# A change to a kernel

A Trainium2 kernel in Tile for eight cores. Each change is traced through the code before it is run; then its result is given, and at the end why.

## The inputs

From the reference program:

~~~python
kernel_name = 'mk_xattn_ffn_d1_seqx_r4_429465'
~~~

The reference program's inputs, by name, type and shape, before any split over the cores:

~~~text
x: bfloat16 [32, 256, 256]
ctx_1024: bfloat16 [32, 256, 256]
L0_xattn_wq: bfloat16 [256, 256]
L0_xattn_bq: bfloat16 [256]
L0_xattn_wk: bfloat16 [256, 256]
L0_xattn_bk: bfloat16 [256]
L0_xattn_wv: bfloat16 [256, 256]
L0_xattn_bv: bfloat16 [256]
L0_xattn_wo: bfloat16 [256, 256]
L0_xattn_bo: bfloat16 [256]
L0_ffn_Wg: bfloat16 [8, 256]
L0_ffn_W1: bfloat16 [8, 512, 256]
L0_ffn_b1: bfloat16 [8, 512]
L0_ffn_A1: bfloat16 [8, 16, 256]
L0_ffn_B1: bfloat16 [8, 512, 16]
L0_ffn_W2: bfloat16 [8, 256, 512]
L0_ffn_b2: bfloat16 [8, 256]
L0_ffn_A2: bfloat16 [8, 16, 512]
L0_ffn_B2: bfloat16 [8, 256, 16]
L0_ffn_W3: bfloat16 [8, 512, 256]
L0_ffn_b3: bfloat16 [8, 512]
L0_ffn_A3: bfloat16 [8, 16, 256]
L0_ffn_B3: bfloat16 [8, 512, 16]
~~~

## The kernel

This version passes the check below. Parts that the changes do not touch are left out, as marked.

~~~python
import numpy as np
import concourse.bass as bass
import concourse.tile as tile
from concourse import mybir
from contextlib import ExitStack
BF = mybir.dt.bfloat16
FP = mybir.dt.float16
F32 = mybir.dt.float32
I32 = mybir.dt.int32
U32 = mybir.dt.uint32
ALU = mybir.AluOpType
ACTF = mybir.ActivationFunctionType
AX = mybir.AxisListType.X
G8 = ("core_a", "core_b", "hbm")
GROUPS = [list(range(8))]
SAFE_BOUND = 70.0
def input_shard_spec():
    spec = {"x": (G8, None, None), "ctx_1024": (G8, None, None)}
    for n in ("W1", "A1", "B1", "W2", "A2", "B2", "W3", "A3", "B3"):
        spec["L0_ffn_" + n] = (G8, None, None)
    for n in ("b1", "b3"):
        spec["L0_ffn_" + n] = (G8, None)
    return spec
def make_consts():
    c = np.zeros((128, 416), np.float32)
    c[:, 0:128] = np.eye(128)
    c[16::32, 128] = 1.0
    for h in range(4):
        c[32 * h:32 * h + 16, 129 + h] = 1.0
        c[32 * h:32 * h + 32, 408 + h] = 1.0
    c[:, 133:261] = np.triu(np.ones((128, 128)), 1)
    c[:, 264:272] = np.arange(8)
    c[0:8, 272:280] = np.triu(np.ones((8, 8)), 1)
    c[0:8, 280:288] = np.triu(np.ones((8, 8)), 0)
    c[:, 288:408] = np.repeat(np.arange(15), 8)
    return c
def kernel(tc, ins, outs):
    nc = tc.nc
    xin, cin = ins["x"], ins["ctx_1024"]
    A = {k[len("L0_xattn_"):]: v for k, v in ins.items() if k.startswith("L0_xattn_")}
    M = {k[len("L0_ffn_"):]: v for k, v in ins.items() if k.startswith("L0_ffn_")}
    out = outs[0]
    NB = 4
    NT = 15
    const_d = nc.inline_tensor(make_consts(), name="const_c")
    es = ExitStack()
    with es:
        cp = es.enter_context(tc.sbuf_pool(name="const", bufs=1))
        wp = es.enter_context(tc.sbuf_pool(name="wall", bufs=1))
        ld_cm = tc.sbuf_pool(name="ld", bufs=1)
        ld = ld_cm.__enter__()
        wqT = cp.tile([128, 2, 16, 32], FP, name="wqT")
        wkT = cp.tile([128, 2, 16, 32], BF, name="wkT")
        va = cp.tile([128, NB, 2, 16, 17], BF, name="va")
        warm = ld.tile([128, 512], BF, name="warm")
        nc.vector.memset(warm[:], 0.0)
        nc.vector.memset(wkT[:], 0.0)
        nc.vector.memset(wqT[:], 0.0)
        nc.vector.memset(va[:, :, :, :, 16:17], 1.0)
        cst = cp.tile([128, 416], F32, name="cst")
        x_sb = cp.tile([128, 8, 256], BF, name="x_sb")
        c_sb = ld.tile([128, 8, 256], BF, name="c_sb")
        wn = {k: ld.tile([128, 2, 256], BF, name="n_" + k) for k in ("wq", "wk", "wv", "wo")}
        xr = xin.rearrange("b (i p) d -> p (b i) d", p=128)
        cr = cin.rearrange("b (i p) d -> p (b i) d", p=128)
        bqc = ld.tile([128, 2], BF, name="bqc")
        nc.sync.dma_start(out=x_sb[:, 0:4, :], in_=xr[:, 0:4, :])
        nc.scalar.dma_start(out=cst[:], in_=const_d[:, :])
        nc.gpsimd.dma_start(out=bqc[:], in_=A["bq"].rearrange("(c p) -> p c", p=128))
        nc.sync.dma_start(out=wn["wk"][:], in_=A["wk"].rearrange("(c p) d -> p c d", p=128))
        nc.scalar.dma_start(out=c_sb[:, 0:4, :], in_=cr[:, 0:4, :])
        nc.sync.dma_start(out=wn["wq"][:], in_=A["wq"].rearrange("(c p) d -> p c d", p=128))
        nc.sync.dma_start(out=wn["wv"][:], in_=A["wv"].rearrange("(c p) d -> p c d", p=128))
        nc.sync.dma_start(out=c_sb[:, 4:8, :], in_=cr[:, 4:8, :])
        nc.sync.dma_start(out=x_sb[:, 4:8, :], in_=xr[:, 4:8, :])
        bvc = cp.tile([128, 2], BF, name="bvc")
        nc.gpsimd.dma_start(out=bvc[:], in_=A["bv"].rearrange("(c p) -> p c", p=128))
        bor = cp.tile([1, 256], BF, name="bor")
        nc.gpsimd.dma_start(out=bor[:], in_=A["bo"].rearrange("(o d) -> o d", o=1))
        wgn = cp.tile([8, 256], BF, name="wgn")
        nc.gpsimd.dma_start(out=wgn[:], in_=M["Wg"][:, :])
        w1n = ld.tile([128, 4, 256], BF, name="w1n")
        w3n = ld.tile([128, 4, 256], BF, name="w3n")
        w2n = ld.tile([128, 2, 512], BF, name="w2n")
        nc.sync.dma_start(out=wn["wo"][:], in_=A["wo"].rearrange("(c p) d -> p c d", p=128))
        nc.sync.dma_start(out=w1n[:], in_=M["W1"].rearrange("e (c p) d -> p (e c) d", p=128))
        nc.sync.dma_start(out=w3n[:], in_=M["W3"].rearrange("e (c p) d -> p (e c) d", p=128))
        nc.sync.dma_start(out=w2n[:], in_=M["W2"].rearrange("e (c p) h -> p (e c) h", p=128))
        bn = {}
        for k, n in (("B1", 4), ("B3", 4), ("B2", 2)):
            bn[k] = ld.tile([128, n, 16], BF, name="n_" + k)
            nc.sync.dma_start(out=bn[k][:], in_=M[k].rearrange("e (c p) r -> p (e c) r", p=128))
        an = {}
        for k in ("A1", "A3"):
            an[k] = ld.tile([16, 256], BF, name="n_" + k)
            nc.sync.dma_start(out=an[k][:], in_=M[k].rearrange("e r d -> (e r) d"))
        an["A2"] = ld.tile([16, 512], BF, name="n_A2")
        nc.sync.dma_start(out=an["A2"][:], in_=M["A2"].rearrange("e r h -> (e r) h"))
        bcol = {}
        for k in ("b1", "b3"):
            bcol[k] = ld.tile([128, 4], BF, name="n_" + k)
            nc.sync.dma_start(out=bcol[k][:], in_=M[k].rearrange("e (c p) -> p (e c)", p=128))
        b2n = cp.tile([8, 256], BF, name="b2n")
        nc.sync.dma_start(out=b2n[:], in_=M["b2"][:, :])
        zd = [tc.dram_tile([NT * 128, 256], FP, name="zd%d" % h) for h in range(2)]
        yd = [tc.dram_tile([NT * 128, 256], BF, name="yd%d" % h) for h in range(2)]
        zero = cp.tile([128, 256], FP, name="zero")
        nc.vector.memset(zero[:], 0.0)
        for h in range(2):
            nc.sync.dma_start(out=zd[h][:].rearrange("(t p) d -> p t d", p=128),
                              in_=zero[:].unsqueeze(1).to_broadcast([128, NT, 256]))
        idf = cst[:, 0:128]
        kaug = cst[:, 128:129]
        hmask = cst[:, 408:412]
        blk = cp.tile([128, 4], BF, name="blk")
        nc.vector.tensor_copy(blk[:], cst[:, 129:133])
        idb = cp.tile([128, 128], BF, name="idb")
        idh = cp.tile([128, 128], FP, name="idh")
        onesr = cp.tile([1, 128], BF, name="onesr")
        neghalf = cp.tile([128, 8], F32, name="neghalf")
        nc.gpsimd.memset(onesr[:], 1.0)
        nc.gpsimd.memset(neghalf[:], -0.5)
        nc.vector.tensor_copy(idh[:], idf)
        nc.vector.tensor_copy(idb[:], idf)
        wvT = cp.tile([128, 2, 256], BF, name="wvT")
        woT = cp.tile([128, 2, 256], BF, name="woT")
        wgT = cp.tile([128, 2, 8], FP, name="wgT")
        bop = cp.tile([128, 256], F32, name="bop")
        wall = wp.tile([128, 8, 3072], FP, name="wall")
        wmine = wp.tile([128, 3072], FP, name="wmine")
        qT = cp.tile([128, NB, 4, 256], FP, name="qT")
        kT = cp.tile([128, NB, 4, 256], FP, name="kT")
        xres = cp.tile([128, 8, 256], F32, name="xres")
        x2 = cp.tile([128, 8, 256], F32, name="x2")
        z = cp.tile([128, 8, 256], FP, name="z")
        gates = cp.tile([128, 8, 8], F32, name="gates")
        wts = cp.tile([128, 8, 2], F32, name="wts")
        pos = cp.tile([128, 8, 2], U32, name="pos")
        triub = cp.tile([128, 128], BF, name="triub")
        onesb = cp.tile([128, 128], BF, name="onesb")
        trib = cp.tile([8, 16], BF, name="trib")
        nc.gpsimd.memset(onesb[:], 1.0)
        nc.vector.tensor_copy(triub[:], cst[:, 133:261])
        nc.vector.tensor_copy(trib[:], cst[0:8, 272:288])
        iota8 = cst[:, 264:272]
        def ln_stats(wk, src, nm):
            st = wk.tile([128, 2, 6], F32, name="st" + nm, tag="st")
            mv = wk.tile([128, 2, 2], F32, name="mv" + nm, tag="mv")
            for i in range(2):
                nc.vector.bn_stats(st[:, i, :], src[:, i, :])
            for i in range(2):
                nc.vector.bn_aggr(mv[:, i, :], st[:, i, :])
            rs = wk.tile([128, 2], F32, name="rs" + nm, tag="rs")
            nc.gpsimd.tensor_scalar(rs[:], mv[:, :, 1], 1e-5, None, ALU.add)
            nc.gpsimd.tensor_tensor(rs[:], rs[:], neghalf[:, 0:2], ALU.pow)
            return mv, rs
        def ln_norm(src, dst, mv, rs):
            for i in range(2):
                nc.vector.tensor_scalar(dst[:, i, :], src[:, i, :], mv[:, i, 0:1], rs[:, i:i + 1], ALU.subtract, ALU.mult)
            nc.vector.memset(dst[:, :, 255:256], 1.0)
        safe = cp.tile([1, 1], I32, name="safe")
        with tc.psum_pool(name="p0", bufs=1) as pp, tc.sbuf_pool(name="s0", bufs=2) as wk, tc.manual_schedule():
            wps = pp.tile([128, 512], F32, name="wps", tag="nq", bufs=1)
            for _ in range(9):
                nc.tensor.matmul(wps[:], lhsT=warm[:, 0:128], rhs=warm[:], start=True, stop=True)
            wqf = ld.tile([128, 2, 256], FP, name="wqf")
            wql = cp.tile([128, 2], F32, name="wql")
            def wtrans(k, dst, src, dt, idn):
                t_ps = pp.tile([128, 2, 256], dt, name="t_ps", tag="t", bufs=2)
                for dc in range(2):
                    for oc in range(2):
                        nc.tensor.transpose(t_ps[:, dc, oc * 128:(oc + 1) * 128], src[:, oc, dc * 128:(dc + 1) * 128], idn[:])
                if k in ("wq", "wk"):
                    for dc in range(2):
                        o_ = dst[:, dc, :, 0:16]
                        i_ = t_ps[:, dc, :].rearrange("p (h r) -> p h r", r=16)
                        if k == "wk":
                            nc.scalar.copy(o_, i_)
                        else:
                            nc.vector.tensor_scalar(o_, i_, 0.25, None, ALU.mult)
                else:
                    nc.vector.tensor_copy(dst[:], t_ps[:])
            xv = [x_sb[:, 2 * b:2 * b + 2, :] for b in range(NB)]
            lns, xns, xnTs, cTs = {}, {}, {}, {}
            def d_stats(b):
                lns[b] = ln_stats(wk, xv[b], "a")
            def d_norm(b):
                xns[b] = wk.tile([128, 2, 256], FP, name="xn")
                ln_norm(xv[b], xns[b], *lns[b])
            def trans_c(b):
                cb = c_sb[:, 2 * b:2 * b + 2, :]
                cTs[b] = wk.tile([128, 2, 256], BF, name="cT")
                t2 = pp.tile([128, 2, 256], BF, name="t2", tag="t", bufs=2)
                for i in range(2):
                    for dc in range(2):
                        nc.tensor.transpose(t2[:, dc, i * 128:(i + 1) * 128], cb[:, i, dc * 128:(dc + 1) * 128], idb[:])
                nc.scalar.copy(cTs[b][:], t2[:])
            def trans_x(b):
                xnTs[b] = wk.tile([128, 2, 256], FP, name="xnT")
                t1 = pp.tile([128, 2, 256], FP, name="t1", tag="t", bufs=2)
                for i in range(2):
                    for dc in range(2):
                        nc.tensor.transpose(t1[:, dc, i * 128:(i + 1) * 128], xns[b][:, i, dc * 128:(dc + 1) * 128], idh[:])
                nc.vector.tensor_copy(xnTs[b][:], t1[:])
            def proj(b, w_, s_, d_):
                for gp in range(2):
                    pj = pp.tile([128, 2, 256], F32, name="pj", tag="pj", bufs=4)
                    for k in range(2):
                        g = gp * 2 + k
                        for dc in range(2):
                            nc.tensor.matmul(pj[:, k, :],
                                             lhsT=w_[:, dc, 4 * g:4 * g + 4, :].rearrange("p h r -> p (h r)"),
                                             rhs=s_[:, dc, :], start=(dc == 0), stop=(dc == 1))
                    if d_ is kT:
                        nc.scalar.activation(d_[:, b, 2 * gp:2 * gp + 2, :], pj[:], ACTF.Identity, bias=kaug)
                    else:
                        nc.scalar.copy(d_[:, b, 2 * gp:2 * gp + 2, :], pj[:])
            def proj_v(b):
                pv = pp.tile([128, 2, 256], F32, name="pv", tag="pj", bufs=4)
                for tt in range(2):
                    for dc in range(2):
                        nc.tensor.matmul(pv[:, tt, :], lhsT=cTs[b][:, dc, tt * 128:(tt + 1) * 128], rhs=wvT[:, dc, :],
                                         start=(dc == 0), stop=(dc == 1))
                nc.vector.tensor_copy(va[:, b, :, :, 0:16], pv[:].rearrange("p t (h r) -> p t h r", r=16))
            nsq = pp.tile([128, 2, NB, 2, 16], F32, name="nsq", tag="nq", bufs=1)
            sqs = {}
            def square(b, j):
                t = (qT, kT)[j]
                sqs[b, j] = wk.tile([128, 4, 256], BF, name="sq%d" % j, bufs=NB)
                (nc.gpsimd if j and b < 2 else nc.vector).tensor_tensor(sqs[b, j][:], t[:, b], t[:, b], ALU.mult)
            def norms(b, j):
                for s in range(2):
                    for g in range(4):
                        nc.tensor.matmul(nsq[:, j, b, s, 4 * g:4 * g + 4], lhsT=sqs[b, j][:, g, s * 128:(s + 1) * 128],
                                         rhs=blk[:], start=True, stop=True)
            bts = {}
            def w_fold(wi, wk_, bk_, ak_):
                wf = wk.tile([128, 4, 256], FP, name="wf%d" % wi, bufs=1)
                lastc = wk.tile([128, 4], F32, name="lc%d" % wi, bufs=1)
                nc.gpsimd.tensor_copy(lastc[:], wk_[:, :, 255])
                for c in range(4):
                    nc.gpsimd.tensor_scalar(wf[:, c, :], wk_[:, c, :], lastc[:, c:c + 1], None, ALU.subtract)
                nc.gpsimd.tensor_copy(wf[:, :, 255], bcol[bk_][:])
                af = wk.tile([16, 256], FP, name="af%d" % wi, bufs=1)
                al = wk.tile([16, 1], F32, name="al%d" % wi, bufs=1)
                nc.gpsimd.tensor_copy(al[:], an[ak_][:, 255:256])
                nc.gpsimd.tensor_scalar(af[:], an[ak_][:], al[:, 0:1], None, ALU.subtract)
                bts[wi] = (wf, af)
            def w_prep(wi, Bk_):
                bt_ps = pp.tile([16, 512], BF, name="btp", tag="t", bufs=2)
                for c in range(4):
                    nc.tensor.transpose(bt_ps[:, c * 128:(c + 1) * 128], bn[Bk_][:, c, :], idb[:])
                bt = wk.tile([16, 512], FP, name="bt%d" % wi, bufs=1)
                nc.vector.tensor_copy(bt[:], bt_ps[:])
                bts[wi] += (bt,)
            def w_acc(wi, dc):
                wf, af, bt = bts[wi]
                acc = pp.tile([128, 512], F32, name="acc", tag="pj", bufs=4)
                nc.tensor.matmul(acc[:], lhsT=af[:, dc * 128:(dc + 1) * 128], rhs=bt[:], start=True, stop=False,
                                 skip_group_check=True)
                for c in range(4):
                    nc.tensor.matmul(acc[:, c * 128:(c + 1) * 128], lhsT=wf[:, c, dc * 128:(dc + 1) * 128],
                                     rhs=idh[:], start=False, stop=(c == 3), skip_group_check=True)
                nc.scalar.copy(wmine[:, wi * 1024 + dc * 512: wi * 1024 + (dc + 1) * 512], acc[:])
            def w2_prep():
                bt_ps = pp.tile([16, 256], BF, name="btp2", tag="t", bufs=2)
                for c in range(2):
                    nc.tensor.transpose(bt_ps[:, c * 128:(c + 1) * 128], bn["B2"][:, c, :], idb[:])
                bt2 = wk.tile([16, 256], BF, name="bt2", bufs=1)
                nc.vector.tensor_copy(bt2[:], bt_ps[:])
                bts[2] = bt2
            def w2_acc(hp):
                bt2 = bts[2]
                acc = pp.tile([128, 512], F32, name="acc2", tag="pj", bufs=4)
                for k in range(2):
                    hc = hp * 2 + k
                    nc.tensor.matmul(acc[:, k * 256:(k + 1) * 256], lhsT=an["A2"][:, hc * 128:(hc + 1) * 128], rhs=bt2[:],
                                     start=(k == 0), stop=False, skip_group_check=True)
                    for dc in range(2):
                        nc.tensor.matmul(acc[:, k * 256 + dc * 128:k * 256 + (dc + 1) * 128],
                                         lhsT=w2n[:, dc, hc * 128:(hc + 1) * 128], rhs=idb[:],
                                         start=False, stop=(k == 1 and dc == 1), skip_group_check=True)
                nc.scalar.copy(wmine[:, 2048 + hp * 512:2048 + (hp + 1) * 512], acc[:])
            d_stats(0)
            nc.vector.tensor_copy(wql[:], wn["wq"][:, :, 255])
            for c in range(2):
                nc.vector.tensor_scalar(wqf[:, c, :], wn["wq"][:, c, :], wql[:, c:c + 1], None, ALU.subtract)
            nc.vector.tensor_copy(wqf[:, :, 255], bqc[:])
            wtrans("wk", wkT, wn["wk"], BF, idb)
            trans_c(0)
            d_stats(1)
            d_norm(0)
            wtrans("wq", wqT, wqf, FP, idh)
            wtrans("wv", wvT, wn["wv"], BF, idb)
            proj(0, wkT, cTs[0], kT)
            for b in range(NB):
# ... lines 297 to 304 left out
                    d_stats(b + 2)
                square(b, 0)
                if b == 1:
                    w_fold(0, w1n, "b1", "A1")
                if b == 2:
                    w_fold(1, w3n, "b3", "A3")
                if b + 1 < NB:
                    proj(b + 1, wkT, cTs[b + 1], kT)
            for b in range(NB):
                norms(b, 0)
                norms(b, 1)
            nm2 = wk.tile([128, 2], F32, name="nm2")
            nc.vector.reduce_max(nm2[:], nsq[:].rearrange("p j b s h -> p j (b s h)"), axis=AX)
            nt_ = pp.tile([1, 2, 128], F32, name="nt_", tag="acc", bufs=1)
            for j in range(2):
                nc.tensor.matmul(nt_[:, j, :], lhsT=nm2[:, j:j + 1], rhs=idf, start=True, stop=True)
            nm1 = wk.tile([1, 2], F32, name="nm1")
            nc.vector.reduce_max(nm1[:], nt_[:], axis=AX)
            bmx = wk.tile([1, 1], F32, name="bmx")
            nc.vector.tensor_tensor(bmx[:], nm1[:, 0:1], nm1[:, 1:2], ALU.mult)
            nc.vector.tensor_scalar(safe[:], bmx[:], SAFE_BOUND * SAFE_BOUND, None, ALU.is_le)
            w_prep(0, "B1")
            w_prep(1, "B3")
            w2_prep()
            for dc in range(2):
                w_acc(0, dc)
            for dc in range(2):
                w_acc(1, dc)
            for hp in range(2):
                w2_acc(hp)
            wtrans("wo", woT, wn["wo"], BF, idb)
            bvr = wk.tile([128, 2, 128], BF, name="bvr", bufs=1)
            nc.vector.tensor_copy(bvr[:], bvc[:].unsqueeze(2).to_broadcast([128, 2, 128]))
            bo_ps = pp.tile([128, 256], F32, name="bo_ps", tag="acc", bufs=1)
            nc.tensor.matmul(bo_ps[:], lhsT=onesr[:], rhs=bor[:], start=True, stop=False)
            for dc in range(2):
                nc.tensor.matmul(bo_ps[:], lhsT=bvr[:, dc, :], rhs=woT[:, dc, :], start=False, stop=(dc == 1))
            nc.vector.tensor_copy(bop[:], bo_ps[:])
            wgf = wk.tile([8, 256], FP, name="wgf", bufs=1)
            wgl = wk.tile([8, 1], F32, name="wgl", bufs=1)
            nc.vector.tensor_copy(wgl[:], wgn[:, 255:256])
            nc.vector.tensor_scalar(wgf[:], wgn[:], wgl[:, 0:1], None, ALU.subtract)
            g_ps = pp.tile([128, 2, 8], FP, name="g_ps", tag="t", bufs=2)
            for dc in range(2):
                nc.tensor.transpose(g_ps[:, dc, :], wgf[:, dc * 128:(dc + 1) * 128], idh[0:8, 0:8])
            nc.vector.tensor_copy(wgT[:], g_ps[:])
        ld_cm.__exit__(None, None, None)
        sv = nc.values_load(safe[0:1, 0:1], min_val=0, max_val=1)
        with tc.If(sv < 1, preferred_fallthrough_block=False):
            with tc.psum_pool(name="pm", bufs=2) as pp, tc.sbuf_pool(name="sm", bufs=2) as wk:
                for b in range(NB):
                    for sc in range(2):
                        m = wk.tile([128, 4, 4], F32, name="m")
                        for g in range(4):
                            s_ps = pp.tile([128, 4, 512], F32, name="ms", bufs=1)
                            for hh in range(4):
                                nc.tensor.matmul(s_ps[:, hh, 0:256],
                                                 lhsT=qT[32 * hh:32 * hh + 32, b, g, sc * 128:(sc + 1) * 128],
                                                 rhs=kT[32 * hh:32 * hh + 32, b, g, :], start=True, stop=True)
                            nc.vector.reduce_max(m[:, g, :], s_ps[:, :, 0:256], axis=AX)
                        mz = wk.tile([128, 4, 4, 32], FP, name="mz")
                        nc.vector.memset(mz[:], 0.0)
                        nc.vector.tensor_scalar(mz[:, :, :, 16], m[:], -1.0, None, ALU.mult)
                        mt = pp.tile([128, 4, 128], FP, name="mt")
                        for g in range(4):
                            nc.tensor.transpose(mt[:, g, :], mz[:, g, :, :].rearrange("p h r -> p (h r)"), idh[:])
                        q_ = qT[:, b, :, sc * 128:(sc + 1) * 128]
                        nc.vector.tensor_tensor(q_, q_, mt[:], ALU.add)
        oh = cp.tile([128, 8, 2, 8], F32, name="oh")
        mask = cp.tile([128, 8, 8], BF, name="mask")
        rks = cp.tile([128, 8, 8], F32, name="rks")
        texp = [cp.tile([1, NT], I32, name="texp%d" % h) for h in range(2)]
        ntot = [cp.tile([1, 1], I32, name="ntot%d" % h) for h in range(2)]
        scat = [[], []]
        SYNC = mybir.DependencyInfo(mybir.DependencyClass.Sync, mybir.DependencyReason.DATA)
# ... lines 380 to 384 left out
        with tc.psum_pool(name="apsum", bufs=1) as pp, tc.sbuf_pool(name="awork", bufs=2) as wk, tc.manual_schedule():
            todo = {}
            winc.append(cc.remote_dma_broadcast_einops(wall[:], wmine[:], remote_sem=wrecv, repeat="R p f -> S p R f"))
            for b in range(NB):
                nc.gpsimd.tensor_tensor(xres[:, 2 * b:2 * b + 2, :], x_sb[:, 2 * b:2 * b + 2, :],
                                        bop[:].unsqueeze(1).to_broadcast([128, 2, 256]), ALU.add)
            def at(u, f, *a):
                todo.setdefault(u, []).append((f, a))
            st_, gTs = {}, {}
            def p_tr(b):
                oT = wk.tile([128, 2, 256], FP, name="oT")
                t3 = pp.tile([128, 2, 256], FP, name="t3", tag="mm", bufs=2)
                for dc in range(2):
                    for i in range(2):
                        nc.tensor.transpose(t3[:, dc, i * 128:(i + 1) * 128], st_[b][:, i, dc * 128:(dc + 1) * 128], idh[:])
                nc.vector.tensor_copy(oT[:], t3[:])
                st_[b] = oT
            def p_out(b):
                oT = st_[b]
                po = pp.tile([128, 2, 256], F32, name="po", tag="mm", bufs=2)
                for sc in range(2):
                    for dc in range(2):
                        nc.tensor.matmul(po[:, sc, :], lhsT=oT[:, dc, sc * 128:(sc + 1) * 128], rhs=woT[:, dc, :],
                                         start=(dc == 0), stop=(dc == 1))
                x2b = x2[:, 2 * b:2 * b + 2, :]
                nc.vector.tensor_tensor(x2b, po[:], xres[:, 2 * b:2 * b + 2, :], ALU.add)
                zb = z[:, 2 * b:2 * b + 2, :]
                ln_norm(x2b, zb, *ln_stats(wk, x2b, "b"))
            def p_zt(b):
                zb = z[:, 2 * b:2 * b + 2, :]
                zT = wk.tile([128, 2, 256], FP, name="zT")
                t4 = pp.tile([128, 2, 256], FP, name="t4", tag="mm", bufs=2)
                for i in range(2):
                    for dc in range(2):
                        nc.tensor.transpose(t4[:, dc, i * 128:(i + 1) * 128], zb[:, i, dc * 128:(dc + 1) * 128], idh[:])
                nc.vector.tensor_copy(zT[:], t4[:])
                st_[b] = zT
            def p_lg(b):
                zT = st_[b]
                lg = pp.tile([128, 2, 8], F32, name="lg", tag="mm", bufs=2)
# ... lines 425 to 428 left out
                l_sb = wk.tile([128, 2, 8], F32, name="l_sb")
                nc.vector.tensor_copy(l_sb[:], lg[:])
                mx = wk.tile([128, 2, 8], F32, name="mx")
                ix = wk.tile([128, 2, 8], U32, name="ix")
# ... lines 433 to 436 left out
                ixf = wk.tile([128, 2, 2], F32, name="ixf")
                nc.vector.tensor_copy(ixf[:], ix[:, :, 0:2])
                ohb = oh[:, 2 * b:2 * b + 2, :, :]
                nc.vector.tensor_tensor(ohb, iota8.unsqueeze(1).unsqueeze(1).to_broadcast([128, 2, 2, 8]),
                                        ixf[:].unsqueeze(3).to_broadcast([128, 2, 2, 8]), ALU.is_equal)
                nc.vector.tensor_tensor(mask[:, 2 * b:2 * b + 2, :], ohb[:, :, 0, :], ohb[:, :, 1, :], ALU.add)
                dd = wk.tile([128, 2], F32, name="dd")
                nc.vector.tensor_tensor(dd[:], mx[:, :, 0], mx[:, :, 1], ALU.subtract)
                st_[b] = dd
            def p_rank(b):
                dd = st_[b]
                rk = pp.tile([128, 2, 8], F32, name="rk", tag="mm", bufs=2)
                q0 = (b // 2) * 4
                for i in range(2):
                    q = 2 * b + i
                    nc.tensor.matmul(rk[:, i, :], lhsT=triub[:], rhs=mask[:, q, :], start=True, stop=(q == q0))
                    for qq in range(q0, q):
                        nc.tensor.matmul(rk[:, i, :], lhsT=onesb[:], rhs=mask[:, qq, :], start=False, stop=(qq == q - 1))
                nc.vector.tensor_copy(rks[:, 2 * b:2 * b + 2, :], rk[:])
                th = wk.tile([128, 2], F32, name="th")
                nc.scalar.activation(th[:], dd[:], ACTF.Tanh, scale=0.5)
                wb = wts[:, 2 * b:2 * b + 2, :]
                nc.vector.tensor_scalar(wb[:, :, 0], th[:], 0.5, 0.5, ALU.mult, ALU.add)
                nc.vector.tensor_scalar(wb[:, :, 1], th[:], -0.5, 0.5, ALU.mult, ALU.add)
                gp = wk.tile([128, 2, 2, 8], F32, name="gp")
                nc.gpsimd.tensor_tensor(gp[:], oh[:, 2 * b:2 * b + 2], wb.unsqueeze(3).to_broadcast([128, 2, 2, 8]), ALU.mult)
                nc.gpsimd.tensor_tensor(gates[:, 2 * b:2 * b + 2, :], gp[:, :, 0, :], gp[:, :, 1, :], ALU.add)
            def p_b2a(b):
                gT_ps = pp.tile([8, 256], F32, name="gT_ps", tag="mm", bufs=2)
                for i in range(2):
                    nc.tensor.transpose(gT_ps[:, i * 128:(i + 1) * 128], gates[:, 2 * b + i, :], idf)
                gTs[b] = wk.tile([8, 256], BF, name="gT")
                nc.vector.tensor_copy(gTs[b][:], gT_ps[:])
            def p_b2b(b):
                b_ps = pp.tile([128, 2, 256], F32, name="b_ps", tag="mm", bufs=2)
                for i in range(2):
                    nc.tensor.matmul(b_ps[:, i, :], lhsT=gTs[b][:, i * 128:(i + 1) * 128], rhs=b2n[:], start=True, stop=True)
                nc.vector.tensor_tensor(x2[:, 2 * b:2 * b + 2, :], x2[:, 2 * b:2 * b + 2, :], b_ps[:], ALU.add)
            def p_cnt(h):
                cn = pp.tile([8, 1], F32, name="cn", tag="mm", bufs=2)
                for q in range(4):
                    nc.tensor.matmul(cn[:], lhsT=mask[:, 4 * h + q, :], rhs=onesb[:, 0:1], start=(q == 0), stop=(q == 3))
                ni = wk.tile([8, 1], I32, name="ni")
                nc.vector.tensor_scalar(ni[:], cn[:], 127.0, None, ALU.add)
                nc.vector.tensor_scalar(ni[:], ni[:], 7, None, ALU.logical_shift_right)
                nb = wk.tile([8, 128], BF, name="nb")
                nc.vector.tensor_copy(nb[:], ni[:].to_broadcast([8, 128]))
                st_["n", h] = nb
            def p_pos(h):
                nb = st_["n", h]
                bs = pp.tile([128, 16], F32, name="bs", tag="mm", bufs=2)
                nc.tensor.matmul(bs[:], lhsT=nb[:], rhs=trib[:], start=True, stop=True)
                bse = wk.tile([128, 16], F32, name="bse")
                nc.vector.tensor_copy(bse[:], bs[:])
                rb = wk.tile([128, 4, 8], F32, name="rb")
                nc.vector.scalar_tensor_tensor(rb[:], bse[:, 0:8].unsqueeze(1).to_broadcast([128, 4, 8]), 128.0,
                                               rks[:, 4 * h:4 * h + 4, :], ALU.mult, ALU.add)
                pr = wk.tile([128, 4, 2, 8], F32, name="pr")
                nc.vector.tensor_tensor(pr[:], oh[:, 4 * h:4 * h + 4], rb[:].unsqueeze(2).to_broadcast([128, 4, 2, 8]), ALU.mult)
                pf = wk.tile([128, 4, 2], F32, name="pf")
                nc.vector.reduce_sum(pf[:], pr[:], axis=AX)
                nc.vector.tensor_copy(pos[:, 4 * h:4 * h + 4, :], pf[:])
                te = wk.tile([1, NT, 8], F32, name="te")
                nc.vector.tensor_tensor(te[:], bse[0:1, 8:16].unsqueeze(1).to_broadcast([1, NT, 8]),
                                        cst[0:1, 288:408].rearrange("p (t e) -> p t e", e=8), ALU.is_le)
                tf = wk.tile([1, NT], F32, name="tf")
                nc.vector.reduce_sum(tf[:], te[:], axis=AX)
                nc.vector.tensor_scalar(texp[h][:], tf[:], 7.0, None, ALU.min)
                nc.vector.tensor_copy(ntot[h][:], bse[0:1, 15:16])
            def p_scat(h, q):
                for k in range(2):
                    ins_ = nc.gpsimd.indirect_dma_start(
                        out=zd[h][:, :], out_offset=bass.IndirectOffsetOnAxis(ap=pos[:, 4 * h + q, k:k + 1], axis=0),
                        in_=z[:, 4 * h + q, :], in_offset=None)
                    key = "scatter%d" % h
                    tc.declare_no_dep(ins_.ins, group=key, reason="routed rows have slots of their own")
                    tc.add_to_no_dep_group(key, ins_.ins)
                    scat[h].append(ins_.ins)
            for b in range(NB):
                u0 = 8 * b + 8
                d = (0, 1, 5, 6, 7, 8, 9) if b < 3 else (0, 1, 2, 3, 4, 5, 6)
                at(u0 + d[0], p_tr, b)
                at(u0 + d[1], p_out, b)
                at(u0 + d[2], p_zt, b)
                at(u0 + d[3], p_lg, b)
                at(u0 + d[4], p_rank, b)
                if b % 2:
                    at(u0 + d[4], p_cnt, b // 2)
                    at(u0 + d[5], p_pos, b // 2)
                    for q in range(4):
                        at(u0 + d[5], p_scat, b // 2, q)
                at(u0 + d[5], p_b2a, b)
                at(u0 + d[6], p_b2b, b)
            NU = NB * 8
            osbs = {}
            o_ps = {}
            pTs = {}
            qm = wk.tile([128, 2, 4, 4, 256], FP, name="qm", bufs=1)
            def q_mask(b, j):
                nc.vector.tensor_scalar(qm[:, b % 2, j], qT[:, b], hmask[:, j:j + 1], None, ALU.mult)
            for j in range(4):
                q_mask(0, j)
                for b in range(1, NB):
                    at(8 * b - 5 + j, q_mask, b, j)
            def scores(u):
                if True:
                    b, hp = u // 8, u % 8
                    s_ps = pp.tile([128, 2, 2, 256], F32, name="s_ps", tag="s", bufs=2)
                    pT = wk.tile([128, 2, 2, 256], BF, name="pT", tag="pT", bufs=3)
                    pTs[u] = pT
                    g, j0 = hp // 2, 2 * (hp % 2)
                    for tt in range(2):
                        nc.tensor.matmul(s_ps[:, tt], lhsT=kT[:, b, g, tt * 128:(tt + 1) * 128],
                                         rhs=qm[:, b % 2, j0:j0 + 2, g, :], start=True, stop=True)
                    nc.scalar.activation(pT[:], s_ps[:], ACTF.Exp)
            scores(0)
            for u in range(NU):
                if u + 1 < NU:
                    scores(u + 1)
                for v in (u,):
                    b, hp = v // 8, v % 8
                    hq = hp // 4
                    if hp % 4 == 0:
                        o_ps[0] = pp.tile([128, 2, 8, 17], F32, name="o", tag="o", bufs=2)
# ... lines 561 to 567 left out
                    if hp % 4 == 3:
                        if hq == 0:
                            st_[b] = wk.tile([128, 2, 256], FP, name="osb")
                        rc = wk.tile([128, 2, 8], F32, name="rc", tag="rc")
                        nc.vector.reciprocal(rc[:], o_ps[0][:, :, :, 16])
                        nc.vector.tensor_tensor(st_[b][:, :, hq * 128:(hq + 1) * 128].rearrange("p s (h r) -> p s h r", r=16),
                                                o_ps[0][:, :, :, 0:16],
                                                rc[:].unsqueeze(3).to_broadcast([128, 2, 8, 16]), ALU.mult)
                for f, a in todo.get(u, ()):
                    f(*a)
            def load_tiles(h):
                zg = wk.tile([128, NT, 256], FP, name="zg%d" % h, bufs=1)
                for c in range(0, NT, 5):
                    ld = nc.sync.dma_start(out=zg[:, c:c + 5, :],
                                           in_=zd[h][c * 128:(c + 5) * 128, :].rearrange("(t p) d -> p t d", p=128))
                    for s_ in scat[h]:
                        tc.add_manual_dep(ld.ins, s_.name, SYNC, reason="rows of every scatter")
                return zg
            def expert_tiles(h, zg, t0, t1, step):
                zT, gs, gT = {}, {}, {}
                _, ev = nc.values_load_multi_w_load_instructions(
                    texp[h][0:1, t0:t1], engines=[mybir.EngineType.PE], min_val=0, max_val=7,
                    skip_runtime_bounds_check_because="clamped to 7 by the router")
                def s0(t):
                    tz = pp.tile([128, 2, 128], FP, name="tz", tag="mm", bufs=2)
                    for dc in range(2):
                        nc.tensor.transpose(tz[:, dc, :], zg[:, t, dc * 128:(dc + 1) * 128], idh[:])
                    zT[t] = wk.tile([128, 2, 128], FP, name="zTt", tag="zTt", bufs=3)
                    nc.scalar.copy(zT[t][:], tz[:])
                def s1(t):
                    hh = pp.tile([128, 2, 512], F32, name="hh", tag="s", bufs=2)
                    for wi in range(2):
                        for dc in range(2):
                            o_ = wi * 1024 + dc * 512
                            nc.tensor.matmul(hh[:, wi, :], lhsT=zT[t][:, dc, :],
                                             rhs=wall[:, bass.ds(ev[t - t0], 1), o_:o_ + 512].rearrange("p o f -> p (o f)"),
                                             start=(dc == 0), stop=(dc == 1))
                    sl = wk.tile([128, 512], BF, name="sl", tag="sl")
                    nc.scalar.activation(sl[:], hh[:, 0, :], ACTF.Silu)
                    gs[t] = wk.tile([128, 512], BF, name="gg", tag="gg")
                    nc.vector.tensor_tensor(gs[t][:], sl[:], hh[:, 1, :], ALU.mult)
                def s2(t):
                    tg = pp.tile([128, 4, 128], BF, name="tg", tag="mm", bufs=2)
                    for c in range(4):
                        nc.tensor.transpose(tg[:, c, :], gs[t][:, c * 128:(c + 1) * 128], idb[:])
                    gT[t] = wk.tile([128, 4, 128], BF, name="gTt", tag="gTt")
                    nc.vector.tensor_copy(gT[t][:], tg[:])
                def s3(t):
                    y = pp.tile([128, 256], F32, name="y", tag="o", bufs=2)
                    for c in range(4):
                        o_ = 2048 + c * 256
                        nc.tensor.matmul(y[:], lhsT=gT[t][:, c, :],
                                         rhs=wall[:, bass.ds(ev[t - t0], 1), o_:o_ + 256].rearrange("p o f -> p (o f)"),
                                         start=(c == 0), stop=(c == 3))
                    yb = wk.tile([128, 256], BF, name="yb", tag="yb", bufs=3)
                    nc.scalar.copy(yb[:], y[:])
                    nc.sync.dma_start(out=yd[h][t * 128:(t + 1) * 128, :], in_=yb[:])
# ... lines 625 to 639 left out
            def c_gather(b):
                yg = wk.tile([128, 2, 2, 256], BF, name="yg", tag="yg", bufs=2)
                for i in range(2):
                    for k in range(2):
                        nc.gpsimd.indirect_dma_start(
                            out=yg[:, i, k, :], out_offset=None, in_=yd[b // 2][:, :],
                            in_offset=bass.IndirectOffsetOnAxis(ap=pos[:, 2 * b + i, k:k + 1], axis=0))
                ygs[b] = yg
            def c_out(b):
                yg = ygs[b]
                ob = wk.tile([128, 2, 256], BF, name="ob", tag="ob")
# ... lines 651 to 654 left out
                every = wk.tile([128, 8, 512], BF, name="every", tag="every", bufs=2)
# ... lines 656 to 663 left out
            SB = NU + NT + 2
# ... lines 665 to 678 left out
~~~

## The check

Each version is built for the chip and then run in the instruction-level simulator with its race detector on. The run must end, and the outputs must be finite and agree with the reference within bounds. A version can fail by a data race, a semaphore race, a deadlock, NaN or inf, wrong values, a read of memory that it has not written, or a refusal by the build. The simulator fills memory that was never written with NaN and refuses most reads of bytes that still belong to an earlier tile. Tile gives a tile its slot at its first write; tiles of one tag take their slots in the order in which the code first writes them, while other ready work may be reordered; a deadlock over slots is found when the kernel is built. The race detector takes semaphore waits and drains, with what follows from them, as order. Queue order serves between TensorE's matmuls and transposes, except in the row-tile case below; on another engine it does not order a compute instruction's write after an earlier compute instruction's read, whatever the distance. It also counts as data races, when nothing orders them, two engines on one PSUM bank and 32-partition quadrant, reads included; two matmuls from different row tiles of one tiling mode into one bank and quadrant; and two Pool instructions in which different Q7 cores both read or both write the same 16 partitions, the cores being counted from each operand's start partition. A wait on an engine's compute instruction covers its earlier compute instructions. Most reads of SBUF or PSUM bytes last written under another tensor's name are refused, padding included.

## Change 1, to the kernel above

~~~diff
--- before.py
+++ after.py
@@ -22,7 +22,7 @@
         spec["L0_ffn_" + n] = (G8, None)
     return spec
 def make_consts():
-    c = np.zeros((128, 416), np.float32)
+    c = np.zeros((128, 440), np.float32)
     c[:, 0:128] = np.eye(128)
     c[16::32, 128] = 1.0
     for h in range(4):
@@ -33,6 +33,8 @@
     c[0:8, 272:280] = np.triu(np.ones((8, 8)), 1)
     c[0:8, 280:288] = np.triu(np.ones((8, 8)), 0)
     c[:, 288:408] = np.repeat(np.arange(15), 8)
+    c[:, 416:424] = 512 * np.arange(8)
+    c[:, 424:439] = 128 * np.arange(15)
     return c
 def kernel(tc, ins, outs):
     nc = tc.nc
@@ -57,7 +59,7 @@
         nc.vector.memset(wkT[:], 0.0)
         nc.vector.memset(wqT[:], 0.0)
         nc.vector.memset(va[:, :, :, :, 16:17], 1.0)
-        cst = cp.tile([128, 416], F32, name="cst")
+        cst = cp.tile([128, 440], F32, name="cst")
         x_sb = cp.tile([128, 8, 256], BF, name="x_sb")
         c_sb = ld.tile([128, 8, 256], BF, name="c_sb")
         wn = {k: ld.tile([128, 2, 256], BF, name="n_" + k) for k in ("wq", "wk", "wv", "wo")}
@@ -102,13 +104,13 @@
             nc.sync.dma_start(out=bcol[k][:], in_=M[k].rearrange("e (c p) -> p (e c)", p=128))
         b2n = cp.tile([8, 256], BF, name="b2n")
         nc.sync.dma_start(out=b2n[:], in_=M["b2"][:, :])
-        zd = [tc.dram_tile([NT * 128, 256], FP, name="zd%d" % h) for h in range(2)]
+        zd = [tc.dram_tile([4096, 256], FP, name="zd%d" % h) for h in range(2)]
         yd = [tc.dram_tile([NT * 128, 256], BF, name="yd%d" % h) for h in range(2)]
         zero = cp.tile([128, 256], FP, name="zero")
         nc.vector.memset(zero[:], 0.0)
         for h in range(2):
             nc.sync.dma_start(out=zd[h][:].rearrange("(t p) d -> p t d", p=128),
-                              in_=zero[:].unsqueeze(1).to_broadcast([128, NT, 256]))
+                              in_=zero[:].unsqueeze(1).to_broadcast([128, 32, 256]))
         idf = cst[:, 0:128]
         kaug = cst[:, 128:129]
         hmask = cst[:, 408:412]
@@ -136,6 +138,7 @@
         gates = cp.tile([128, 8, 8], F32, name="gates")
         wts = cp.tile([128, 8, 2], F32, name="wts")
         pos = cp.tile([128, 8, 2], U32, name="pos")
+        posz = cp.tile([128, 8, 2], U32, name="posz")
         triub = cp.tile([128, 128], BF, name="triub")
         onesb = cp.tile([128, 128], BF, name="onesb")
         trib = cp.tile([8, 16], BF, name="trib")
@@ -234,17 +237,17 @@
                         nc.tensor.matmul(nsq[:, j, b, s, 4 * g:4 * g + 4], lhsT=sqs[b, j][:, g, s * 128:(s + 1) * 128],
                                          rhs=blk[:], start=True, stop=True)
             bts = {}
-            def w_fold(wi, wk_, bk_, ak_):
+            def w_fold(eng, wi, wk_, bk_, ak_):
                 wf = wk.tile([128, 4, 256], FP, name="wf%d" % wi, bufs=1)
                 lastc = wk.tile([128, 4], F32, name="lc%d" % wi, bufs=1)
-                nc.gpsimd.tensor_copy(lastc[:], wk_[:, :, 255])
+                eng.tensor_copy(lastc[:], wk_[:, :, 255])
                 for c in range(4):
-                    nc.gpsimd.tensor_scalar(wf[:, c, :], wk_[:, c, :], lastc[:, c:c + 1], None, ALU.subtract)
-                nc.gpsimd.tensor_copy(wf[:, :, 255], bcol[bk_][:])
+                    eng.tensor_scalar(wf[:, c, :], wk_[:, c, :], lastc[:, c:c + 1], None, ALU.subtract)
+                eng.tensor_copy(wf[:, :, 255], bcol[bk_][:])
                 af = wk.tile([16, 256], FP, name="af%d" % wi, bufs=1)
                 al = wk.tile([16, 1], F32, name="al%d" % wi, bufs=1)
-                nc.gpsimd.tensor_copy(al[:], an[ak_][:, 255:256])
-                nc.gpsimd.tensor_scalar(af[:], an[ak_][:], al[:, 0:1], None, ALU.subtract)
+                eng.tensor_copy(al[:], an[ak_][:, 255:256])
+                eng.tensor_scalar(af[:], an[ak_][:], al[:, 0:1], None, ALU.subtract)
                 bts[wi] = (wf, af)
             def w_prep(wi, Bk_):
                 bt_ps = pp.tile([16, 512], BF, name="btp", tag="t", bufs=2)
@@ -281,6 +284,23 @@
                                          lhsT=w2n[:, dc, hc * 128:(hc + 1) * 128], rhs=idb[:],
                                          start=False, stop=(k == 1 and dc == 1), skip_group_check=True)
                 nc.scalar.copy(wmine[:, 2048 + hp * 512:2048 + (hp + 1) * 512], acc[:])
+            def out_weights():
+                wtrans("wo", woT, wn["wo"], BF, idb)
+                bvr = wk.tile([128, 2, 128], BF, name="bvr", bufs=1)
+                nc.vector.tensor_copy(bvr[:], bvc[:].unsqueeze(2).to_broadcast([128, 2, 128]))
+                bo_ps = pp.tile([128, 256], F32, name="bo_ps", tag="nq2", bufs=1)
+                nc.tensor.matmul(bo_ps[:], lhsT=onesr[:], rhs=bor[:], start=True, stop=False)
+                for dc in range(2):
+                    nc.tensor.matmul(bo_ps[:], lhsT=bvr[:, dc, :], rhs=woT[:, dc, :], start=False, stop=(dc == 1))
+                nc.vector.tensor_copy(bop[:], bo_ps[:])
+                wgf = wk.tile([8, 256], FP, name="wgf", bufs=1)
+                wgl = wk.tile([8, 1], F32, name="wgl", bufs=1)
+                nc.vector.tensor_copy(wgl[:], wgn[:, 255:256])
+                nc.vector.tensor_scalar(wgf[:], wgn[:], wgl[:, 0:1], None, ALU.subtract)
+                g_ps = pp.tile([128, 2, 8], FP, name="g_ps", tag="t", bufs=2)
+                for dc in range(2):
+                    nc.tensor.transpose(g_ps[:, dc, :], wgf[:, dc * 128:(dc + 1) * 128], idh[0:8, 0:8])
+                nc.vector.tensor_copy(wgT[:], g_ps[:])
             d_stats(0)
             nc.vector.tensor_copy(wql[:], wn["wq"][:, :, 255])
             for c in range(2):
@@ -305,9 +325,8 @@
                     d_stats(b + 2)
                 square(b, 0)
                 if b == 1:
-                    w_fold(0, w1n, "b1", "A1")
-                if b == 2:
-                    w_fold(1, w3n, "b3", "A3")
+                    w_fold(nc.gpsimd, 0, w1n, "b1", "A1")
+                    out_weights()
                 if b + 1 < NB:
                     proj(b + 1, wkT, cTs[b + 1], kT)
             for b in range(NB):
@@ -315,7 +334,7 @@
                 norms(b, 1)
             nm2 = wk.tile([128, 2], F32, name="nm2")
             nc.vector.reduce_max(nm2[:], nsq[:].rearrange("p j b s h -> p j (b s h)"), axis=AX)
-            nt_ = pp.tile([1, 2, 128], F32, name="nt_", tag="acc", bufs=1)
+            nt_ = pp.tile([1, 2, 128], F32, name="nt_", tag="nq2", bufs=1)
             for j in range(2):
                 nc.tensor.matmul(nt_[:, j, :], lhsT=nm2[:, j:j + 1], rhs=idf, start=True, stop=True)
             nm1 = wk.tile([1, 2], F32, name="nm1")
@@ -323,6 +342,7 @@
             bmx = wk.tile([1, 1], F32, name="bmx")
             nc.vector.tensor_tensor(bmx[:], nm1[:, 0:1], nm1[:, 1:2], ALU.mult)
             nc.vector.tensor_scalar(safe[:], bmx[:], SAFE_BOUND * SAFE_BOUND, None, ALU.is_le)
+            w_fold(nc.vector, 1, w3n, "b3", "A3")
             w_prep(0, "B1")
             w_prep(1, "B3")
             w2_prep()
@@ -332,22 +352,6 @@
                 w_acc(1, dc)
             for hp in range(2):
                 w2_acc(hp)
-            wtrans("wo", woT, wn["wo"], BF, idb)
-            bvr = wk.tile([128, 2, 128], BF, name="bvr", bufs=1)
-            nc.vector.tensor_copy(bvr[:], bvc[:].unsqueeze(2).to_broadcast([128, 2, 128]))
-            bo_ps = pp.tile([128, 256], F32, name="bo_ps", tag="acc", bufs=1)
-            nc.tensor.matmul(bo_ps[:], lhsT=onesr[:], rhs=bor[:], start=True, stop=False)
-            for dc in range(2):
-                nc.tensor.matmul(bo_ps[:], lhsT=bvr[:, dc, :], rhs=woT[:, dc, :], start=False, stop=(dc == 1))
-            nc.vector.tensor_copy(bop[:], bo_ps[:])
-            wgf = wk.tile([8, 256], FP, name="wgf", bufs=1)
-            wgl = wk.tile([8, 1], F32, name="wgl", bufs=1)
-            nc.vector.tensor_copy(wgl[:], wgn[:, 255:256])
-            nc.vector.tensor_scalar(wgf[:], wgn[:], wgl[:, 0:1], None, ALU.subtract)
-            g_ps = pp.tile([128, 2, 8], FP, name="g_ps", tag="t", bufs=2)
-            for dc in range(2):
-                nc.tensor.transpose(g_ps[:, dc, :], wgf[:, dc * 128:(dc + 1) * 128], idh[0:8, 0:8])
-            nc.vector.tensor_copy(wgT[:], g_ps[:])
         ld_cm.__exit__(None, None, None)
         sv = nc.values_load(safe[0:1, 0:1], min_val=0, max_val=1)
         with tc.If(sv < 1, preferred_fallthrough_block=False):
@@ -373,6 +377,7 @@
         oh = cp.tile([128, 8, 2, 8], F32, name="oh")
         mask = cp.tile([128, 8, 8], BF, name="mask")
         rks = cp.tile([128, 8, 8], F32, name="rks")
+        trow = [cp.tile([1, NT], I32, name="trow%d" % h) for h in range(2)]
         texp = [cp.tile([1, NT], I32, name="texp%d" % h) for h in range(2)]
         ntot = [cp.tile([1, 1], I32, name="ntot%d" % h) for h in range(2)]
         scat = [[], []]
@@ -453,6 +458,13 @@
                     for qq in range(q0, q):
                         nc.tensor.matmul(rk[:, i, :], lhsT=onesb[:], rhs=mask[:, qq, :], start=False, stop=(qq == q - 1))
                 nc.vector.tensor_copy(rks[:, 2 * b:2 * b + 2, :], rk[:])
+                rz = wk.tile([128, 2, 8], F32, name="rz")
+                nc.vector.tensor_tensor(rz[:], rk[:], cst[:, 416:424].unsqueeze(1).to_broadcast([128, 2, 8]), ALU.add)
+                pz = wk.tile([128, 2, 2, 8], F32, name="pz")
+                nc.vector.tensor_tensor(pz[:], oh[:, 2 * b:2 * b + 2], rz[:].unsqueeze(2).to_broadcast([128, 2, 2, 8]), ALU.mult)
+                pzf = wk.tile([128, 2, 2], F32, name="pzf")
+                nc.vector.reduce_sum(pzf[:], pz[:], axis=AX)
+                nc.vector.tensor_copy(posz[:, 2 * b:2 * b + 2, :], pzf[:])
                 th = wk.tile([128, 2], F32, name="th")
                 nc.scalar.activation(th[:], dd[:], ACTF.Tanh, scale=0.5)
                 wb = wts[:, 2 * b:2 * b + 2, :]
@@ -501,12 +513,21 @@
                                         cst[0:1, 288:408].rearrange("p (t e) -> p t e", e=8), ALU.is_le)
                 tf = wk.tile([1, NT], F32, name="tf")
                 nc.vector.reduce_sum(tf[:], te[:], axis=AX)
-                nc.vector.tensor_scalar(texp[h][:], tf[:], 7.0, None, ALU.min)
+                nc.vector.tensor_scalar(tf[:], tf[:], 7.0, None, ALU.min)
+                nc.vector.tensor_copy(texp[h][:], tf[:])
+                nt8 = wk.tile([1, 8], F32, name="nt8")
+                nc.vector.tensor_tensor(nt8[:], bse[0:1, 8:16], bse[0:1, 0:8], ALU.subtract)
+                nc.vector.tensor_tensor(te[:], te[:], nt8[:].unsqueeze(1).to_broadcast([1, NT, 8]), ALU.mult)
+                tx = wk.tile([1, NT], F32, name="tx")
+                nc.vector.reduce_sum(tx[:], te[:], axis=AX)
+                nc.vector.scalar_tensor_tensor(tx[:], tx[:], -128.0, cst[0:1, 424:439], ALU.mult, ALU.add)
+                nc.vector.scalar_tensor_tensor(tx[:], tf[:], 512.0, tx[:], ALU.mult, ALU.add)
+                nc.vector.tensor_scalar(trow[h][:], tx[:], 3968.0, None, ALU.min)
                 nc.vector.tensor_copy(ntot[h][:], bse[0:1, 15:16])
             def p_scat(h, q):
                 for k in range(2):
                     ins_ = nc.gpsimd.indirect_dma_start(
-                        out=zd[h][:, :], out_offset=bass.IndirectOffsetOnAxis(ap=pos[:, 4 * h + q, k:k + 1], axis=0),
+                        out=zd[h][:, :], out_offset=bass.IndirectOffsetOnAxis(ap=posz[:, 4 * h + q, k:k + 1], axis=0),
                         in_=z[:, 4 * h + q, :], in_offset=None)
                     key = "scatter%d" % h
                     tc.declare_no_dep(ins_.ins, group=key, reason="routed rows have slots of their own")
@@ -514,19 +535,19 @@
                     scat[h].append(ins_.ins)
             for b in range(NB):
                 u0 = 8 * b + 8
-                d = (0, 1, 5, 6, 7, 8, 9) if b < 3 else (0, 1, 2, 3, 4, 5, 6)
+                d = (0, 1, 5, 6, 8, 9, 10, 12) if b < 3 else (0, 1, 2, 3, 4, 5, 6, 7)
                 at(u0 + d[0], p_tr, b)
                 at(u0 + d[1], p_out, b)
                 at(u0 + d[2], p_zt, b)
                 at(u0 + d[3], p_lg, b)
                 at(u0 + d[4], p_rank, b)
+                for i in range(2):
+                    at(u0 + d[4], p_scat, b // 2, 2 * (b % 2) + i)
                 if b % 2:
-                    at(u0 + d[4], p_cnt, b // 2)
-                    at(u0 + d[5], p_pos, b // 2)
-                    for q in range(4):
-                        at(u0 + d[5], p_scat, b // 2, q)
-                at(u0 + d[5], p_b2a, b)
-                at(u0 + d[6], p_b2b, b)
+                    at(u0 + d[5], p_cnt, b // 2)
+                    at(u0 + d[7], p_pos, b // 2)
+                at(u0 + d[6], p_b2a, b)
+                at(u0 + d[7], p_b2b, b)
             NU = NB * 8
             osbs = {}
             o_ps = {}
@@ -535,7 +556,6 @@
             def q_mask(b, j):
                 nc.vector.tensor_scalar(qm[:, b % 2, j], qT[:, b], hmask[:, j:j + 1], None, ALU.mult)
             for j in range(4):
-                q_mask(0, j)
                 for b in range(1, NB):
                     at(8 * b - 5 + j, q_mask, b, j)
             def scores(u):
@@ -549,7 +569,11 @@
                         nc.tensor.matmul(s_ps[:, tt], lhsT=kT[:, b, g, tt * 128:(tt + 1) * 128],
                                          rhs=qm[:, b % 2, j0:j0 + 2, g, :], start=True, stop=True)
                     nc.scalar.activation(pT[:], s_ps[:], ACTF.Exp)
+            q_mask(0, 0)
+            q_mask(0, 1)
             scores(0)
+            q_mask(0, 2)
+            q_mask(0, 3)
             for u in range(NU):
                 if u + 1 < NU:
                     scores(u + 1)
@@ -577,9 +601,11 @@
                     f(*a)
             def load_tiles(h):
                 zg = wk.tile([128, NT, 256], FP, name="zg%d" % h, bufs=1)
-                for c in range(0, NT, 5):
-                    ld = nc.sync.dma_start(out=zg[:, c:c + 5, :],
-                                           in_=zd[h][c * 128:(c + 5) * 128, :].rearrange("(t p) d -> p t d", p=128))
+                _, rv = nc.values_load_multi_w_load_instructions(
+                    trow[h][0:1, 0:NT], engines=[mybir.EngineType.SP], min_val=0, max_val=3968,
+                    skip_runtime_bounds_check_because="clamped to 3968 by the router")
+                for t in range(NT):
+                    ld = nc.sync.dma_start(out=zg[:, t, :], in_=zd[h][bass.ds(rv[t], 128), :])
                     for s_ in scat[h]:
                         tc.add_manual_dep(ld.ins, s_.name, SYNC, reason="rows of every scatter")
                 return zg
~~~

### Trace

1. Hunks in order.
 - `make_consts` and `cst` grow from 416 to 440 columns: 512·e at 416:424, 128·t at 424:439.
 - `zd` grows from 1920 to 4096 rows, and the zero broadcast from 15 to 32.
 - New tile `posz` [128,8,2] U32.
 - `w_fold` takes an engine: index 0 stays on Pool, index 1 moves to Vector after `safe`.
 - `out_weights()` holds the old wo/bo/wg block, called at b == 1. `bo_ps` and `nt_` change tag from "acc" to "nq2".
 - New `trow` tiles [1,15] I32.
 - `p_rank` adds `rz`, `pz`, `pzf` and writes `posz`.
 - `p_pos` adds `nt8`, `tx` and writes `trow`.
 - `p_scat` indexes with `posz`. The units `d` change, and scatters run per batch.
 - `q_mask(0, j)` is split around `scores(0)`.
 - `load_tiles` issues 15 loads at register rows.

2. Constants. Columns 408:412 are `hmask`, and 416:424 and 424:439 do not meet them. The `cst` load moves `const_d[:, :]`, now [128,440], so widths agree. Column 439 is written as 0 and not read.

3. Scatter rows. A half holds 4·128 = 512 tokens, and a token's two experts are distinct, so one expert gets at most 512 rows. `rk` uses a strictly upper `triub` plus all earlier `mask[:, qq, :]` from `q0 = (b // 2) * 4`, so rank is 0..511 and restarts per half. `rz` is rank + 512·e. `oh` is 1 for one expert, so the sum gives 512·e + rank, at most 3584+511 = 4095. That fits 4096 rows and is exact in fp32. Rows are unique, which the Trainium skill's DMA page requires for a plain scatter.

4. Shapes and engines in `p_rank`. `rz` takes `rk` from PSUM and `cst` from SBUF: one PSUM tensor input, both from partition 0. `pz` is [128,2,2,8] from `oh[:, 2b:2b+2]` and `rz` broadcast on the k axis; the reduction leaves [128,2,2], matching `posz[:, 2b:2b+2, :]`. `rk` now has two Vector readers, and its "mm" slot is released after both. Tile draws these edges.

5. Are the scatter inputs written first? For b = 1, u0 = 16 and `d[4]` = 8: unit 24 holds `p_rank(1)` and then `p_scat(0, 2)` and `p_scat(0, 3)`, which read `posz[:, 2..3]` and `z[:, 2..3]`. `p_out(1)` wrote that z at unit 17. For b = 0 the units are 16 and q = 0,1. For b = 3 `p_rank` is at unit 36; masks 4,5 come from `p_lg(2)` at 30 and masks 6,7 from 35. Closed by the append order of the `at` calls.

6. Do scatters race with the zero fill? The no-dep group holds only scatters, so the fill's write edge remains. The fill covers 32·128 = 4096 rows, so rows without a token read as zeros.

7. The tile row. With n = (2,1,0,3,...), exclusive sums are 0,2,3,3 and inclusive 2,3,3,6. At t = 0: `te` all 0, tf = 0, row 0. At t = 1: row 128. At t = 2: te[0] = 1, tf = 1, tx = 2, giving -256+256+512 = 512. At t = 3: te = 1 for e = 0,1,2, tf = 3, tx = 3, row 1536, expert 3's first row. So zero-tile experts are skipped properly.

8. The unused tail. If ntot = 8 and t = 14: tf = 8 is cut to 7, tx = 8, and 1792-1024+3584 = 4352 is cut to 3968. Reading 3968:4096 stays in bounds on filled memory. No value is negative, because t is at least the tiles counted by `te`. A valid t has offset at most 384, so its row is at most 3968 and the minimum does not alter it.

9. Does the `pos` numbering still match? `pos` remains 128·exclusive + rank, used for gathers from `yd`. Tile t of `zg` carries expert row 128·(t − start), so output row t·128 + p equals 128·start + rank. The two layouts agree.

10. `load_tiles`: `zg[:, t, :]` is [128,256] and the source is 128 rows of 256, all fp16. Each of 15 loads takes a Sync edge from every member of `scat[h]`. Is that list full, and `trow[h]` written? The function is defined after the `u` loop through unit 31. `p_pos(0)` is at 28, so half 0 is settled. Half 1 has scatters at 32 and 36, and `p_pos(1)` moves from 37 to 39. The call for half 1 is in left-out lines, and `SB = NU + NT + 2` is 49. The printed lines do not show a call before 39. This remains the main uncertainty.

11. SP loads 15 register values per half, all bounded by 3968 with 128 rows inside 4096. The Trainium skill does not say how many registers SP has. The values serve only the next 15 loads, and nothing printed shows an excess.

12. PSUM of `p0`: nq 1, t 2, pj 4, nq2 1 makes 8 banks, as acc did before. `bo_ps` is 1024 B and `nt_` 1024 B. `nt_` follows `bo_ps` in the one slot, and `nc.vector.tensor_copy(bop[:], bo_ps[:])` stands in the earlier code. Both `nt_` halves are written before `reduce_max`, so no stale name is read.

13. Could `out_weights` at b == 1 make a slot cycle? `t_ps` is consumed inside `wtrans`, `bo_ps` and `g_ps` inside the function. Each wait points to an earlier line, as do the waits on `wn["wo"]`, `bor`, `bvc` and `wgn` loads. Lines 297 to 304 are left out, but the printed `trans_c` and `trans_x` also consume their own "t" tiles. Closed.

14. `w_fold(nc.vector, 1, ...)` sets `bts[1]` before `w_prep(1, "B3")` appends to it, and before `ld_cm.__exit__`. Its operands are SBUF from partition 0 with fp32 [P,1] scalars, legal on Vector. Column 255 is overwritten after the subtraction, in the same order as before.

15. `q_mask`: `scores(0)` has g = 0, j0 = 0, reading j = 0,1, both written above it. `scores(1)` reads j = 2,3, written before the loop. Batches 1 to 3 keep their units.

16. Moved units: `p_b2a` at d[6] precedes `p_b2b` at d[7]; `p_cnt` at d[5] precedes `p_pos` at d[7], which reads `st_["n", h]`. `rks` for both batches of the half is ready. The last unit, 39, is below 49. SBUF grows by about 1 KiB.

17. Forecast. The riskiest new access is the register-addressed read `zd[h][bass.ds(rv[t], 128), :]`. It is closed by the minimum at 3968, the 4096-row fill and the dependency on every scatter. What remains is the unseen call point of `load_tiles(1)` against unit 39 and the register count. No fault follows from the printed lines, so a pass is expected.

Verdict before the run: it passes the check (chance of passing: 80 in 100).

### Result

The version passed the check.

## Why change 1 passed

A near version read memory that it had not written, or went out of bounds:

~~~text
concourse.bass_interp.WorkerFailure: Worker process crashed during simulation: 1 (exit code 1), 2 (exit code 1), 3 (exit code 1), 4 (exit code 1), 5 (exit code 1), 6 (exit code 1), 7 (exit code 1), 8 (exit code 1)
Worker 1 raised RuntimeError: Attempt to read data for sbuf tensor qm_996 (id: 134) accessed memory that's potentially conflicting with
- c_sb_113 (line 64, id: 12)
- n_wk_115 (line 65, id: 14)
(The other workers' errors are in this exception's `raised`, and on stderr.)
~~~

From that version to this one:

~~~diff
--- before.py
+++ after.py
@@ -557,8 +557,4 @@
                 nc.vector.tensor_scalar(qm[:, b % 2, j], qT[:, b], hmask[:, j:j + 1], None, ALU.mult)
             for j in range(4):
-                if j < 2:
-                    q_mask(0, j)
-                else:
-                    at(0, q_mask, 0, j)
                 for b in range(1, NB):
                     at(8 * b - 5 + j, q_mask, b, j)
@@ -574,5 +570,9 @@
                                          rhs=qm[:, b % 2, j0:j0 + 2, g, :], start=True, stop=True)
                     nc.scalar.activation(pT[:], s_ps[:], ACTF.Exp)
+            q_mask(0, 0)
+            q_mask(0, 1)
             scores(0)
+            q_mask(0, 2)
+            q_mask(0, 3)
             for u in range(NU):
                 if u + 1 < NU:
~~~

The easiest place to break was the split of the first head masks. `scores(0)` has g = 0 and j0 = 0 and reads `qm` columns j = 0 and 1. `scores(1)` has hp = 1, so j0 = 2, and reads j = 2 and 3. In the loop, trip u = 0 calls `scores(u + 1)` before `for f, a in todo.get(u, ()):`. The lines `q_mask(0, 2)` and `q_mask(0, 3)` stand after `scores(0)` and before that loop, so both columns are written in code before `scores(1)` reads them.

The near version used `at(0, q_mask, 0, j)` for j of 2 and 3. Those writes came at the end of trip 0, after `scores(1)` had issued its matmuls, so Tile saw a read with no earlier write. The message reports a read of `qm` meeting `c_sb` and `n_wk`. Both are `ld` tiles, released by `ld_cm.__exit__`, and `qm` lies over their bytes; of the printed reads of `qm`, only the matmuls of `scores(1)` take columns that no earlier line has written. The deciding rule is the check's: most reads of bytes that still belong to an earlier tile are refused, the read of `qm` by the matmuls of `scores(1)` among them.

The new scatter rows also hold: 512·e + rank is at most 4095 in 4096 filled rows.

On a chip. No chip run of this version is shown, and a pass in the simulator leaves that open.

The trace in hindsight. The forecast was right. Step 15 decided it: it has `scores(1)` reading j = 2,3 "written before the loop", which is exactly what the near version lacked. Step 17 ranked the register-addressed read of `zd` as riskiest instead; steps 6 and 8 close that one. Steps 10 and 13 leaned on left-out lines, and step 11 on an unknown register count. The pass settles for the build and simulator that `load_tiles(1)` is called late enough after unit 39, that SP takes the 15 values, and that the pool `p0` has no slot cycle.

To carry over. When a write is moved into a per-trip work list, compare where in the trip that list runs with where the pipelined call for the next trip issues its reads, and list which slices each of the first calls reads.
